# A change to a kernel

A Trainium2 kernel in raw Bass. Each change is traced through the code before it is run; then its result is given, and at the end why.

## The inputs

From the reference program:

~~~python
kernel_name = 'mk_xattn_seq_d4_seqx_r8_dd26f0'
~~~

The reference program's inputs, by name, type and shape:

~~~text
x: float32 [16, 64, 128]
ctx_1024: float32 [16, 64, 128]
itok_BxS_0_255: int32 [16, 64]
mask_BxS2_bf1: bool [16, 64]
L0_xattn_sa_in_w: float32 [384, 128]
L0_xattn_sa_in_b: float32 [384]
L0_xattn_sa_out_w: float32 [128, 128]
L0_xattn_sa_out_b: float32 [128]
L0_xattn_ca_q_w: float32 [128, 128]
L0_xattn_ca_q_b: float32 [128]
L0_xattn_ca_k_w: float32 [128, 128]
L0_xattn_ca_k_b: float32 [128]
L0_xattn_ca_v_w: float32 [128, 128]
L0_xattn_ca_v_b: float32 [128]
L0_xattn_ca_o_w: float32 [128, 128]
L0_xattn_ca_o_b: float32 [128]
L0_xattn_ffn_w1: float32 [512, 128]
L0_xattn_ffn_b1: float32 [512]
L0_xattn_ffn_w2: float32 [128, 512]
L0_xattn_ffn_b2: float32 [128]
L0_xattn_ln1_g: float32 [128]
L0_xattn_ln1_b: float32 [128]
L0_xattn_ln2_g: float32 [128]
L0_xattn_ln2_b: float32 [128]
L0_xattn_ln3_g: float32 [128]
L0_xattn_ln3_b: float32 [128]
L1_xattn_W_state: float32 [128, 128]
L1_xattn_b_state: float32 [128]
L1_xattn_W_token: float32 [128, 128]
L1_xattn_b_token: float32 [128]
L1_xattn_W_out: float32 [128, 128]
L1_xattn_b_out: float32 [128]
L1_xattn_W_upd: float32 [256, 128]
L1_xattn_b_upd: float32 [128]
L1_xattn_ln_gamma: float32 [128]
L1_xattn_ln_beta: float32 [128]
L2_xattn_Wq: float32 [128, 128]
L2_xattn_bq: float32 [128]
L2_xattn_Wk: float32 [128, 128]
L2_xattn_bk: float32 [128]
L2_xattn_Wv: float32 [128, 128]
L2_xattn_bv: float32 [128]
L2_xattn_W1: float32 [512, 128]
L2_xattn_b1: float32 [512]
L2_xattn_W2: float32 [128, 512]
L2_xattn_b2: float32 [128]
L2_xattn_ln_g: float32 [128]
L2_xattn_ln_b: float32 [128]
L3_xattn_gamma_q: float32 [128]
L3_xattn_gamma_kv: float32 [128]
L3_xattn_Wq: float32 [128, 128]
L3_xattn_Wk: float32 [128, 128]
L3_xattn_Wv: float32 [128, 128]
L3_xattn_Wo: float32 [128, 128]
~~~

## The kernel

This version passes the check below. Parts that the changes do not touch are left out, as marked.

~~~python
import concourse.bass as bass
from concourse import mybir
from contextlib import ExitStack
B, T, D, H, DH = 16, 64, 128, 16, 8
TOK = B * T
G = 4
GB = B // G
GT = GB * T
NJ = GT // 128
R = 4
HH = H // R
STRIDE = 4
K16 = T // STRIDE
F_CHUNKS = 4
# ... lines 15 to 29 left out
        "l3_gq", "l3_gk", "f_b1_0", "f_b1_1", "f_b1_2", "f_b1_3", "g_b1_0", "g_b1_1", "g_b1_2", "g_b1_3"]
SMALL = {"head": (0, 4), "sel": (4, 4), "key": (8, 4), "half_head": (12, 32), "half_head_key": (44, 32), "pos": (76, 2)}
SMALL_N = 78
PATTERNS = ["halves", "later", "earlier"]
ATT = ["sa", "ca", "l1", "l2", "l3"]
MASKS = {"l1": 1, "l2": 2, "l3": 2}
# ... lines 36 to 43 stand in the diff
X_OF = {"x0": 0, "x1": 1, "x2": 0, "x3": 1, "x4": 0, "x5": 1, "x6": 0}
X_FROM = {"x1": "sa", "x2": "ca", "x3": "f", "x4": "l1", "x5": "l2"}
X_IN = {"sa": "x0", "ca": "x1", "f": "x2", "l1": "x3", "l2": "x4", "g": "x5", "l3": "x6"}
X_OUT = {"sa": "x1", "ca": "x2", "f": "x3", "l1": "x4", "l2": "x5"}
OWN = {"q": ["q_kept"], "m": ["m_row"], "av": ["divide"], "flip": ["attT"], "z": ["scale"], "flip_x": ["ln"],
       "h": ["gelu"], "y": ["x6"], "ms": ["floor"], "out": ["fin"], "k": ["k_kept"], "v": ["v_even", "v_odd"],
       "weights": ["weights_kept"], "ctx_rows": ["ctx_normed"]}
def turn_readers(k):
    step, name, g, i = k
    if step == "s":
        return [("max", name, g, 0)]
# ... lines 55 to 60 stand in the diff
    def add(engine, cost, step, name="", g=0, i=0, after=()):
        after = [k + (0,) * (4 - len(k)) for k in after]
        jobs[step, name, g, i] = (engine, cost * SLOW if engine == "pe" else cost, after)
        return (step, name, g, i)
    groups = range(G)
    for n, (name, t) in enumerate((("x", 4), ("w1", 4.5), ("cols", 4.5), ("small", 5), ("patterns", 7), ("ctx", 9), ("w2", 12),
                                   ("w3", 16), ("rest", 19))):
        add(f"load{n}", t, "load", name)
    def load(name):
        return ("load", name, 0, 0)
    w = [None] * 5
    for i, (cost, kept, after) in enumerate(((2.6, .6, [load("w2")]), (2., .6, [load("w3")]), (.8, .3, [load("w3")]),
                                             (3., .7, []), (.3, .5, []))):
        before = {2: [w[0]], 3: [w[2]], 4: [w[3]]}.get(i, [])
        x = add("pe", cost, "weights", "", W_BANK[i], i, after=after + before)
        w[i] = add("dve", kept, "weights_kept", "", W_BANK[i], i, after=[x])
    ones = add("pool", 2.5, "ones")
# ... lines 78 to 86 stand in the diff
    cms = add("act", 4., "ctx_ms", after=[load("rest")])
    crs = add("pool", 1.9, "ctx_rs", after=[cms])
    ctx_scaled = add("dve", 1.2, "ctx_scale", after=[crs])
    for g in groups:
        k = add("pe", .35, "ctx_rows", "", g, after=[ctx_scaled])
        add("act", .3, "ctx_normed", "", g, after=[k])
    for name in ATT:
        for g in groups:
            after = [load("w1"), load("x")] if name == "sa" else [load("w2"), load("ctx")]
# ... lines 96 to 105 stand in the diff
    for g in groups:
# ... lines 107 to 114 stand in the diff
                stacked.append(patterns)
# ... lines 116 to 122 stand in the diff
                s = add("pe", {"ca": .5, "l2": 1.8, "l1": 1.5}.get(name, 1.2), "s", name, g, after=stacked)
# ... lines 124 to 131 stand in the diff
                if name == "l3":
                    p = add("dve", 1.2, "square", name, g, i, after=[p])
                k = [add("pe", .75, "av", name, g, i, after=[p, ("v_even", name, g)] + k
                         + ([("v_odd", name, g)] if name != "ca" else []))]
            k = add("dve", .8, "divide", name, g, after=k)
            k = add("pe", .35, "flip", name, g, after=[k])
            return add("act", .4, "attT", name, g, after=[k])
        def norm(name, k):
# ... lines 140 to 143 left out
            k = add("dve", .42, "scale", name, g, after=[k])
            k = add("pe", .35, "flip_x", name, g, after=[k])
            return add("act", .45, "ln", name, g, after=[k])
        def hidden(name, k):
            for i in range(2):
                h = add("pe", .9, "h", name, g, i, after=[k])
                k = add("act", .95, "gelu", name, g, i, after=[h] + (bands + [cms] if name == "f" else []))
            return k
        k = norm("sa", attention("sa", k))
        k = norm("ca", attention("ca", k))
        k = norm("f", hidden("f", k))
        k = norm("l1", attention("l1", k))
        k = norm("l2", attention("l2", k))
        k = hidden("g", k)
        k = add("pe", 1.8, "y", "g", g, after=[k])
        k = add("dve", .48, "x6", "g", g, after=[k])
        k = attention("l3", k)
        k = add("pe", 1.1, "out", "", g, after=[k])
        k = add("act", .4, "fin", "", g, after=[k])
        add("sp", .7, "store", "", g, after=[k])
    users = {}
    for k, (_, _, after) in jobs.items():
        for x in after:
            users.setdefault(x, []).append(k)
    def way(k):
        if k not in tail:
            tail[k] = jobs[k][1] + HOP + max([way(u) for u in users.get(k, [])], default=0)
# ... lines 171 to 174 left out
    while waiting:
        best = None
        for k in ready:
# ... lines 178 to 182 left out
            if step in OWN and g in own and not (step == "av" and i):
                need += [x for x in own_readers(own[g]) if x in jobs]
            if step == "exp":
                u = ts.index(("t", name, g, 0))
                if u >= P_SLOTS:
                    before = ts[u - P_SLOTS]
                    need.append(("av",) + before[1:3] + (P_UNITS[before[1]] - 1,))
# ... lines 190 to 200 left out
        engine, cost, _ = jobs[k]
# ... lines 202 to 208 left out
        ready |= {u for u in users.get(k, []) if u in waiting and all(x in end for x in jobs[u][2])}
        if k[0] in ("s", "t"):
            turns.append(k)
        if k[0] == "t":
            ts.append(k)
        if k[0] in OWN:
# ... lines 215 to 224 left out
for k_ in ORDER:
    SEEN[k_[0]] = NTH[k_] = SEEN.get(k_[0], 0) + 1
TURN = [k_ for k_ in ORDER if k_[0] in ("s", "t")]
T_ORDER = [k_ for k_ in ORDER if k_[0] == "t"]
def nth(step, name="", g=0, i=0):
    return NTH[step, name, g, i]
def nth_all(step, name=""):
    return max(n for k, n in NTH.items() if k[:2] == (step, name))
def nth_of_layer(step, name, g, i=0):
    return sum(k[:2] == (step, name) and n <= NTH[step, name, g, i] for k, n in NTH.items())
def own_before(step, name, g, i=0):
    mine = [k for k in ORDER if k[0] in OWN and k[2] == g and not (k[0] == "av" and k[3])]
# ... lines 237 to 241 left out
def last_av(t):
    return ("av",) + t[1:3] + (P_UNITS[t[1]] - 1,)
def build(nc, a, out):
    F, BF = mybir.dt.float32, mybir.dt.bfloat16
    ALU, ACT, AX = mybir.AluOpType, mybir.ActivationFunctionType, mybir.AxisListType
    ctx = ExitStack()
    with ctx:
        def sb(name, shape, dt=F):
            return ctx.enter_context(nc.sbuf_tensor(f"{name}_sb", shape, dt))
        sems = {}
        def sem(name):
            if name not in sems:
                sems[name] = ctx.enter_context(nc.semaphore(name))
            return sems[name]
# ... lines 256 to 259 left out
        def col(n):
            return V[:, COLS.index(n):COLS.index(n) + 1]
        x_buf = [sb("xa", [128, TOK]), sb("xb", [128, TOK])]
        ctxT = sb("ctxT", [128, TOK])
        ctxN = sb("ctxN", [128, TOK])
        cn = sb("cn", [128, B // 2, 128])
        hid = sb("hid", [128, F_CHUNKS, TOK])
# ... lines 267 to 280 stand in the diff
        m_row = sb("m_row", [128, G, GT], BF)
        rden = sb("rden", [128, G, NJ, H])
        var = sb("var", [128, G, NJ])
        vare = sb("vare", [128, G, NJ])
        rstd = sb("rstd", [128, G, NJ])
# ... lines 286 to 294 left out
        small = sb("small", [128, SMALL_N])
        pat = sb("pat", [128, len(PATTERNS), 2, 64])
        patb = sb("patb", [128, len(PATTERNS), 2, 64], BF)
        sel = sb("sel", [128, HH, 64], BF)
        sel_ca = sb("sel_ca", [128, K16, HH], BF)
        km_u8 = sb("km_u8", [128, TOK], mybir.dt.uint8)
        km = sb("km", [128, TOK], BF)
        band = sb("band", [128, 2, TOK], BF)
# ... lines 303 to 305 left out
        floor = sb("floor", [128, G, NJ])
        bank = [ctx.enter_context(nc.psum_tensor(f"bank{g}", [128, 512], F)) for g in range(G)]
        score = ctx.enter_context(nc.psum_tensor("score", [128, 4, 512], F))
        def const(n):
            a0, w = SMALL[n]
            return small[:, a0:a0 + w]
        def pattern(n):
            return patb[:, PATTERNS.index(n), :, :]
        def X(x):
            return x_buf[X_OF[x]]
        def tok(g):
# ... lines 317 to 326 stand in the diff
            sp.dma_start(x_buf[0][:, tok(0)], a["xT"][:, tok(0)]).then_inc(sem("x_first"), 16)
            sp.dma_start(W[:, 0:FIRST_MATS, :], a["mats"][:, 0:FIRST_MATS, :]).then_inc(sem("w1_loaded"), 16)
            sp.dma_start(V[:], a["cols"]).then_inc(sem("v_loaded"), 16)
            sp.dma_start(small[:], a["small"]).then_inc(sem("small_loaded"), 16)
            sp.dma_start(x_buf[0][:, GT:TOK], a["xT"][:, GT:TOK]).then_inc(sem("x_loaded"), 16)
            sp.dma_start(pat[:].rearrange("p a h n -> p (a h n)"), a["patterns"]).then_inc(sem("pat_loaded"), 16)
            sp.dma_start(ctxT[:], a["ctxT"]).then_inc(sem("ctx_loaded"), 16)
            sp.dma_start(W[:, FIRST_MATS:NEXT_MATS, :], a["mats"][:, FIRST_MATS:NEXT_MATS, :]
                         ).then_inc(sem("w2_loaded"), 16)
# ... lines 336 to 342 stand in the diff
                    sp.dma_start(out[g * GT:(g + 1) * GT, :].rearrange("(j p) d -> p j d", p=128),
                                 fin[:, g, :].rearrange("p (j d) -> p j d", j=NJ)).then_inc(sem("stored"), 16)
            sp.wait_ge(sem("stored"), 16 * G)
        @block.tensor
        def _(pe):
            def take(step, name, g, i=0):
                for reader, n in own_before(step, name, g, i):
                    pe.wait_ge(sem(reader), n)
                return bank[g]
# ... lines 352 to 356 left out
            def mm_onto(o, l, r, start):
                return pe.matmul(o, l, r, start=start, stop=True, skip_group_check=True)
            def x_ready(name, g):
# ... lines 360 to 362 left out
                elif x == "x6":
                    pe.wait_ge(sem("x6"), nth("x6", "g", g))
                else:
                    pe.wait_ge(sem("ln"), nth("ln", X_FROM[x], g))
            def weights(i):
                o = take("weights", "", W_BANK[i], i)
                if i == 0:
                    pe.wait_ge(sem("w1_loaded"), 16)
                    pe.wait_ge(sem("w2_loaded"), 16)
                    for c, n in enumerate(["sa_o", "ca_o", "l1_updT"]):
# ... lines 373 to 380 left out
                elif i == 2:
                    pe.wait_ge(sem("weights_kept"), nth("weights_kept", "", W_BANK[0], 0))
                    pe.wait_ge(sem("v_loaded"), 16)
                    last = mm(o[:, 0:128], mat("l1_outT"), WC[:, WC_OF["l1_upd"], :])
                elif i == 3:
                    pe.wait_ge(sem("weights_kept"), nth("weights_kept", "", W_BANK[2], 2))
                    for name, terms in (("sa", [("sa_vb", WC[:, 0, :]), ("sa_ob", mat("center"))]),
                                        ("ca", [("ca_vb", WC[:, 1, :]), ("ca_ob", mat("center"))]),
                                        ("f", [("f_b2", mat("center"))]),
                                        ("l1", [("l1_tb", WC[:, 8, :]), ("l1_ob", WC[:, WC_OF["l1_upd"], :]),
                                                ("l1_ub", mat("center"))]),
                                        ("l2", [("l2_vb", mat("center"))])):
                        c = ROW_OF[name]
                        for n, (b, m) in enumerate(terms):
                            last = mm(o[:, c:c + 1], m, col(b), start=n == 0, stop=n == len(terms) - 1)
# ... lines 396 to 402 left out
            def source(name, g):
                if name == "sa":
# ... lines 405 to 408 left out
                if name == "l3":
# ... lines 410 to 419 left out
                src = source(name, g)
                for j in range(NJ):
                    t = g * GT + j * 128
                    last = mm(o[:, j * 128:(j + 1) * 128], src[:, t:t + 128], mat(f"{name}_v"))
                last.then_inc(sem("v"), 1)
# ... lines 425 to 431 stand in the diff
                elif name == "l2":
                    pe.wait_ge(sem("patterns"), 1)
                masks = MASKS.get(name, 0)
                width = 64 if name == "ca" else GT
                for j in range(NJ):
                    for n in range(masks + 1):
                        for x in range(2):
                            for r in range(R):
# ... lines 440 to 447 stand in the diff
                                    t = (g * GB + b) * T
                                    mm_onto(oh, ones[rows_of(r, 1), 0:T],
                                            km[rows_of(r, 1), t:t + T].unsqueeze(1).to_broadcast([1, HH, T]), start=True)
                                else:
                                    mm_onto(oh, pattern("halves")[rows_of(r), n, :],
                                            pattern("later")[rows_of(r), n, :].unsqueeze(1).to_broadcast([32, HH, T]),
# ... lines 454 to 458 left out
                pe.wait_ge(sem("ones_ready"), 1)
                for j in range(NJ):
                    last = pe.transpose(o[:, j * 128:(j + 1) * 128],
                                        m_part[:, g, j, :, :].rearrange("p r c -> p (r c)"), identb[:, :])
                last.then_inc(sem("m"), 1)
# ... lines 464 to 483 stand in the diff
                                stat = km[rows_of(r, 1), t:t + T]
                                mov = ones[rows_of(r, 1), :].rearrange("p (h q) -> p h q", h=HH)
                            else:
# ... lines 487 to 505 stand in the diff
                if i == 0:
                    take("av", name, g)
                    pe.wait_ge(sem("v_even"), nth("v_even", name, g))
                    if name != "ca":
                        pe.wait_ge(sem("v_odd"), nth("v_odd", name, g))
                ready = "square" if name == "l3" else "exp"
                pe.wait_ge(sem(ready), nth(ready, name, g, i))
                ve = v_ext[VALUES[name]]
                if name == "ca":
                    p = probs[:, slot, 0:512].rearrange("p (x a j q) -> p x a j q", x=2, a=2, j=NJ)
                    for j in range(NJ):
                        for a_ in range(2):
                            for hf in range(2):
                                for x in range(2):
                                    c = 64 * x + 32 * hf
                                    last = mm(bank[g][c:c + 32, j * 144 + a_ * 72:j * 144 + a_ * 72 + 72],
                                              p[:, x, a_, j, 32 * hf:32 * hf + 32],
                                              ve[:, x, g * NJ + j, 8 * a_:8 * a_ + 8, :].rearrange("p h n -> p (h n)"))
                else:
                    p = probs[:, slot, :].rearrange("p (j x a h q) -> p j x a h q", j=NJ, x=2, a=2, h=HH)
                    for a_ in range(2):
                        for h in range(HH):
                            for hf in range(2):
                                for x in range(2):
                                    c = 64 * x + 32 * hf
                                    o = bank[g][c:c + 32, i * 144 + a_ * 72:i * 144 + a_ * 72 + 72]
                                    last = mm(o.rearrange("p (e h n) -> p e h n", e=2, h=HH)[:, :, h, :],
                                              p[:, i, x, a_, h, 32 * hf:32 * hf + 32],
                                              ve[:, x, g * NJ + i, 8 * a_ + h:8 * a_ + 8:HH, :])
                last.then_inc(sem("av"), 1)
            def flip(step, name, g, signal):
# ... lines 537 to 541 left out
            def centred(name, g):
                bank_ = take("z", name, g)
                if name == "f":
                    pe.wait_ge(sem("gelu"), nth("gelu", "f", g, 1))
                else:
                    pe.wait_ge(sem("attT"), nth("attT", name, g))
                pe.wait_ge(sem("weights_kept"), 5)
                pe.wait_ge(sem("ones_ready"), 1)
                res = WC[:, WC_OF["l1_res"], :] if name == "l1" else mat("center")
                bias = rows[:, ROW_OF[name] * 128:(ROW_OF[name] + 1) * 128]
                mm(bank_[:, 0:GT].rearrange("p (j d) -> p j d", j=NJ), ones_row[:, :],
                   bias.unsqueeze(1).to_broadcast([3, NJ, 128]))
                w = mat("center") if name == "l2" else None if name == "f" else WC[:, WC_OF[name], :]
                for j in range(NJ):
                    t = slice(g * GT + j * 128, g * GT + (j + 1) * 128)
                    terms = [(X(X_IN[name])[:, t], res)]
                    if name == "f":
                        terms += [(hid[:, c, t], WC[:, WC_OF["f"] + c, :]) for c in range(F_CHUNKS)]
                    else:
                        terms.append((attT[:, g, j * 128:(j + 1) * 128], w))
# ... lines 562 to 571 left out
            for step, name, g, i in ORDER:
# ... lines 573 to 584 left out
                elif step == "q":
                    x_ready(name, g)
                    pe.wait_ge(sem("w1_loaded" if name == "sa" else "w2_loaded"), 16)
                    if name == "l3":
# ... lines 589 to 597 left out
                elif step == "av":
                    attend(name, g, i)
                elif step == "flip":
                    flip("flip", name, g, "divide")
                elif step == "z":
                    centred(name, g)
                elif step == "flip_x":
                    flip("flip_x", name, g, "scale")
                elif step == "h":
                    hidden(name, g, i)
                elif step == "y":
                    o = take("y", "g", g)
                    pe.wait_ge(sem("gelu"), nth("gelu", "g", g, 1))
                    for c in range(F_CHUNKS):
                        last = mm(o[:, 0:GT], mat(f"g_w2_{c}"), hid[:, c, tok(g)], start=c == 0,
                                  stop=c == F_CHUNKS - 1)
                    last.then_inc(sem("y"), 1)
                elif step == "ms":
                    o = take("ms", name, g)
# ... lines 617 to 620 left out
                    last.then_inc(sem("ms"), 1)
                elif step == "out":
                    o = take("out", "", g)
                    pe.wait_ge(sem("attT"), nth("attT", "l3", g))
                    for j in range(NJ):
                        oj = o[:, j * 128:(j + 1) * 128]
                        mm(oj, X("x6")[:, g * GT + j * 128:g * GT + (j + 1) * 128], mat("ident"), stop=False)
                        last = mm(oj, attT[:, g, j * 128:(j + 1) * 128], mat("l3_o"), start=False)
                    last.then_inc(sem("out"), 1)
        @block.scalar
# ... lines 631 to 638 stand in the diff
                for f in range(2):
                    dst = v_ext[VALUES[name]][64 * f:64 * f + 64, 1, g * NJ:(g + 1) * NJ, :, :].rearrange(
                        "p j (a e h) n -> p (j a) e h n", e=2, h=HH)
                    last = act.activation(dst[:, :, 1 - f, :, 0:DH],
                                          src[:, :, 1 - f, :].rearrange("p c (h n) -> p c h n", n=DH), ACT.Copy)
                last.then_inc(sem("v_odd"), 1)
            def exps(name, g, i):
                u = T_ORDER.index(("t", name, g, 0))
                act.wait_ge(sem("t"), nth("t", name, g))
                if u >= P_SLOTS:
                    act.wait_ge(sem("av"), nth(*last_av(T_ORDER[u - P_SLOTS])))
                if name == "ca":
                    src = score[:, :, :].rearrange("p a (j n) -> p (a j) n", j=NJ)[:, :, 0:T]
                    dst = probs[:, u % P_SLOTS, 0:8 * T].rearrange("p (c q) -> p c q", q=T)
                else:
                    src = score[:, :, i * GT:(i + 1) * GT]
                    dst = probs[:, u % P_SLOTS, i * 4 * GT:(i + 1) * 4 * GT].rearrange("p (a n) -> p a n", a=4)
                if name == "l3":
                    act.activation(dst, src, ACT.Relu).then_inc(sem("exp"), 1)
                else:
                    act.activation(dst, src, ACT.Exp, scale=SCALE).then_inc(sem("exp"), 1)
            act.wait_ge(sem("v_loaded"), 16)
            for step, name, g, i in ORDER:
                if step == "q_kept":
                    act.wait_ge(sem("q"), nth("q", name, g))
                    if name == "l3":
                        last = act.activation(q_kept[:, g, :], bank[g][:, 0:GT], ACT.Copy)
                    else:
# ... lines 667 to 672 stand in the diff
                    act.wait_ge(sem("cn_loaded"), 16)
                    for n in range(B // 2):
                        last = act.activation(ctx_sq[:, n, :], cn[:, n, :], ACT.Square,
                                              scale=D ** -0.5, accum_out=cms[:, n:n + 1])
                    last.then_inc(sem("ctx_ms"), 1)
                elif step == "ctx_normed":
                    act.wait_ge(sem("ctx_rows"), nth("ctx_rows", g=g))
                    act.activation(ctxN[:, tok(g)], bank[g][:, 0:GT], ACT.Copy).then_inc(sem("ctx_normed"), 1)
                elif step == "m_row":
                    act.wait_ge(sem("m"), nth("m", name, g))
                    act.activation(m_row[:, g, :], bank[g][:, 0:GT // 2].bitcast(BF), ACT.Copy
                                   ).then_inc(sem("m_row"), 1)
                elif step == "exp":
                    exps(name, g, i)
                elif step == "attT":
                    act.wait_ge(sem("flip"), nth("flip", name, g))
                    act.activation(attT[:, g, :], bank[g][:, 0:GT], ACT.Copy).then_inc(sem("attT"), 1)
                elif step == "var":
                    act.wait_ge(sem("z"), nth("z", name, g))
                    for j in range(NJ):
                        last = act.activation(att[:, g, j, :], bank[g][:, j * 128:(j + 1) * 128], ACT.Square,
                                              scale=D ** -0.5, accum_out=var[:, g, j:j + 1])
                    last.then_inc(sem("var"), 1)
                elif step == "ln":
                    act.wait_ge(sem("flip_x"), nth("flip_x", name, g))
                    act.activation(X(X_OUT[name])[:, tok(g)], bank[g][:, 0:GT], ACT.Identity,
                                   bias=col(f"{name}_lb"), scale=col(f"{name}_lg")).then_inc(sem("ln"), 1)
                elif step == "gelu":
# ... lines 701 to 703 left out
                    for c in range(2):
                        cc = 2 * i + c
                        last = act.activation(hid[:, cc, tok(g)], bank[g][:, c * GT:(c + 1) * GT], ACT.Gelu,
                                              bias=col(f"{name}_b1_{cc}"), scale=1.0)
                    last.then_inc(sem("gelu"), 1)
                elif step == "x_sq":
                    act.wait_ge(sem("x6"), nth("x6", "g", g))
                    act.activation(x_sq[:, g, :], X("x6")[:, tok(g)], ACT.Square, scale=D ** -0.5
                                   ).then_inc(sem("x_sq"), 1)
                elif step == "fin":
                    act.wait_ge(sem("out"), nth("out", "", g))
                    act.activation(fin[:, g, :], bank[g][:, 0:GT], ACT.Copy).then_inc(sem("fin"), 1)
        @block.vector
        def _(dve):
            def weights_kept(i):
                dve.wait_ge(sem("weights"), nth("weights", "", W_BANK[i], i))
                o = bank[W_BANK[i]]
# ... lines 721 to 724 left out
                elif i == 3:
                    dve.tensor_copy(row_part[:, 0, :], o[:, 0:5]).then_inc(sem("row_part"), 1)
                    dve.wait_ge(sem("row_part"), 1)
                    dve.tensor_tensor(row_rest[:], o[:, 0:5], row_part[:, 0, :], ALU.subtract).then_inc(sem("row_part"), 1)
                    dve.wait_ge(sem("row_part"), 2)
                    dve.tensor_copy(row_part[:, 1, :], row_rest[:]).then_inc(sem("row_part"), 1)
                    dve.wait_ge(sem("row_part"), 3)
                    last = dve.tensor_tensor(row_part[:, 2, :], row_rest[:], row_part[:, 1, :], ALU.subtract)
# ... lines 733 to 761 stand in the diff
                    src = bank[g][64 * x:64 * x + 64, 0:256].rearrange("p (c e n) -> p c e n", e=2, n=HH * DH)
                    for f in range(2):
                        e = (f + x) % 2
                        dst = v_ext[VALUES[name]][64 * f:64 * f + 64, x, g * NJ:(g + 1) * NJ, :, :].rearrange(
                            "p j (a e h) n -> p (j a) e h n", e=2, h=HH)[:, :, e, :, 0:DH]
                        v = src[:, :, e, :].rearrange("p c (h n) -> p c h n", n=DH)
                        if name == "ca":
                            last = dve.tensor_tensor(dst, v, const("key")[64 * x:64 * x + 64, :].unsqueeze(1).unsqueeze(3)
                                                     .to_broadcast([64, 2 * NJ, HH, DH]), ALU.mult)
                        else:
                            last = dve.tensor_copy(dst, v)
                last.then_inc(sem("v_even"), 1)
            def band_half(i):
                dve.wait_ge(sem("idx_loaded"), 16)
                dve.wait_ge(sem("small_loaded"), 16)
                pos = const("pos")[:, i:i + 1]
# ... lines 778 to 784 stand in the diff
                dve.tensor_scalar(band[:, i, :], dist, 1.0, -BIG, ALU.is_gt, ALU.mult).then_inc(sem("band"), 1)
            def maxima(name, g):
                dve.wait_ge(sem("s"), nth("s", name, g))
                o = m_col[:, g, :, :, :]
                if name == "ca":
                    src = score[:, :, :].rearrange("p r (j n) -> p (r j) n", j=NJ)[:, :, 0:T].rearrange(
                        "p c (k h) -> p c h k", h=HH)
                    o = o.rearrange("p r j h -> p (r j) h")
                else:
                    src = score[:, :, :].rearrange("p r (c k) -> p (r c) k", k=T)
                    o = o.rearrange("p r j h -> p (r j h)")
                dve.tensor_reduce(o, src, AX.X, ALU.max).then_inc(sem("max"), 1)
            def max_parts(name, g):
# ... lines 798 to 800 left out
                dve.tensor_scalar(m_part[:, g, :, :, 0:HH], src, -1.0, None, ALU.mult).then_inc(sem("max_hi"), 1)
                dve.wait_ge(sem("max_hi"), nth("max_parts", name, g))
                dve.tensor_tensor(m_part[:, g, :, :, HH:2 * HH], src, m_part[:, g, :, :, 0:HH], ALU.add
                                  ).then_inc(sem("max_parts"), 1)
            def divide(name, g):
                src = bank[g][:, 0:NJ * 144].rearrange("p (h n) -> p h n", n=DH + 1)
                rd = rden[:, g, :, :].rearrange("p j h -> p (j h)")
                dve.wait_ge(sem("av"), nth("av", name, g, P_UNITS[name] - 1))
                den = src[:, :, DH]
                if name == "l3":
                    dve.wait_ge(sem("floor"), nth("floor", name, g))
                    dve.tensor_tensor(rden[:, g, :, :], den.rearrange("p (j h) -> p j h", j=NJ),
                                      floor[:, g, :].unsqueeze(2).to_broadcast([128, NJ, H]),
                                      ALU.max).then_inc(sem("den_floored"), 1)
                    dve.wait_ge(sem("den_floored"), nth_of_layer("divide", name, g))
                    den = rd
                dve.reciprocal(rd, den).then_inc(sem("rden"), 1)
                dve.wait_ge(sem("rden"), nth("divide", name, g))
                dve.tensor_tensor(att[:, g, :, :].rearrange("p j (h n) -> p (j h) n", n=DH), src[:, :, 0:DH],
                                  rd.unsqueeze(2).to_broadcast([128, NJ * H, DH]), ALU.mult
                                  ).then_inc(sem("divide"), 1)
# ... lines 822 to 829 stand in the diff
                    dve.wait_ge(sem("km_loaded"), 16)
                    dve.tensor_scalar(km[:], km_u8[:], -1.0, KEY_BIG, ALU.add, ALU.mult).then_inc(sem("key_mask"), 1)
                elif step == "band":
                    band_half(i)
                elif step == "gammas":
                    dve.wait_ge(sem("w3_loaded"), 16)
                    dve.wait_ge(sem("v_loaded"), 16)
                    for n, c in (("l3_q", "l3_gq"), ("l3_k", "l3_gk"), ("l3_v", "l3_gk")):
                        last = dve.tensor_scalar(mat(n), mat(n), col(c), None, ALU.mult)
                    last.then_inc(sem("gammas"), 1)
                elif step == "ctx_scale":
                    dve.wait_ge(sem("ctx_rs"), 1)
                    dve.tensor_tensor(cn[:], cn[:], crs[:].unsqueeze(2).to_broadcast([128, B // 2, 128]), ALU.mult
# ... lines 843 to 847 left out
                elif step == "divide":
                    divide(name, g)
                elif step == "scale":
                    dve.wait_ge(sem("rstd"), nth("rstd", name, g))
                    dve.tensor_tensor(att[:, g, :, :], bank[g][:, 0:GT].rearrange("p (j d) -> p j d", j=NJ),
                                      rstd[:, g, :].unsqueeze(2).to_broadcast([128, NJ, 128]), ALU.mult
                                      ).then_inc(sem("scale"), 1)
                elif step == "x6":
                    dve.wait_ge(sem("y"), nth("y", "g", g))
                    dve.scalar_tensor_tensor(X("x6")[:, tok(g)], bank[g][:, 0:GT], col("g_b2"), X("x5")[:, tok(g)],
                                             ALU.add, ALU.add).then_inc(sem("x6"), 1)
                elif step == "floor":
                    dve.wait_ge(sem("ms"), nth("ms", name, g))
                    dve.tensor_scalar(floor[:, g, :], bank[g][:, 0:NJ], EPS_DEN / SCALE ** 2,
                                      EPS_RMS * EPS_DEN / SCALE ** 2, ALU.mult, ALU.add).then_inc(sem("floor"), 1)
                elif step == "square":
# ... lines 864 to 866 left out
                    dve.tensor_tensor(p, p, p, ALU.mult).then_inc(sem("square"), 1)
        @block.gpsimd
        def _(pool):
            pool.memset(half[:], -0.5).then_inc(sem("half_ready"), 1)
            for step, name, g, i in ORDER:
# ... lines 872 to 878 left out
                elif step == "sel":
                    pool.wait_ge(sem("small_loaded"), 16)
                    pool.tensor_copy(sel[:], const("sel").unsqueeze(2).to_broadcast([128, HH, 64])).then_inc(sem("sel"), 1)
                    pool.tensor_copy(sel_ca[:], const("sel").unsqueeze(1).to_broadcast([128, K16, HH])
                                     ).then_inc(sem("sel"), 1)
# ... lines 884 to 887 left out
                elif step == "v_base":
                    ve = v_ext[VALUES[name]]
                    pool.wait_ge(sem("small_loaded"), 16)
                    pool.memset(ve[:], 0.0).then_inc(sem("v_zero"), 1)
                    pool.wait_ge(sem("v_zero"), nth("v_base", name))
                    mask = const("half_head_key" if name == "ca" else "half_head").rearrange("p (x h) -> p x h", x=2)
                    pool.tensor_copy(ve[:, :, :, :, DH], mask.unsqueeze(2).to_broadcast([128, 2, G * NJ, H])
                                     ).then_inc(sem("v_base"), 1)
# ... lines 896 to 908 left out
def constants():
# ... lines 910 to 923 left out
    small = np.zeros((128, SMALL_N), np.float32)
# ... lines 925 to 930 left out
def kernel(**inp):
# ... lines 932 to 974 left out
    small, patterns = constants()
# ... lines 976 to 994 left out
~~~

## The check

Each version is built for the chip and then run in the instruction-level simulator with its race detector on. The run must end, and the outputs must be finite and agree with the reference within bounds. A version can fail by a data race, a semaphore race, a deadlock, NaN or inf, wrong values, a read of memory that it has not written, or a refusal by the build. The simulator fills memory that was never written with NaN and refuses most reads of bytes that still belong to an earlier tile.

## Change 1, to the kernel above

~~~diff
--- before.py
+++ after.py
@@ -36,8 +36,10 @@
 P_UNITS = {"sa": NJ, "ca": 1, "l1": NJ, "l2": NJ, "l3": NJ}
 P_SLOTS = 3
 KEYS = {"sa": 0, "l1": 1, "l2": 2, "l3": 0}
-VALUES = {"sa": 0, "ca": 1, "l1": 2, "l2": 3, "l3": 0}
-N_KEYS, N_VALUES = 3, 4
+VALUES = {"sa": 0, "ca": 1, "l1": 2, "l2": 0, "l3": 2}
+V_BEFORE = {"l2": "sa", "l3": "l1"}
+HEADS = {"sa": 0, "l1": 1, "l2": 0}
+N_KEYS, N_HEADS, N_VALUES = 3, 2, 3
 WC_OF = {"sa": 0, "ca": 1, "l1_upd": 2, "l1_res": 3, "f": 4, "l1": 8}
 ROW_OF = {"sa": 0, "ca": 1, "f": 2, "l1": 3, "l2": 4}
 W_BANK = {0: 3, 1: 2, 2: 3, 3: 3, 4: 3}
@@ -55,6 +57,8 @@
     return [("exp", name, g, x) for x in range(P_UNITS[name])]
 def own_readers(k):
     step, name, g, i = k
+    if step == "k" and name == "ca":
+        return [("k_heads", name, g, 0)]
     return [(r,) + k[1:] for r in OWN[step]] if step != "av" else [("divide", name, g, 0)]
 def timetable():
     jobs, tail = {}, {}
@@ -78,9 +82,9 @@
     consts = add("pool", 1.5, "sel", after=[load("small")])
     patterns = add("pool", 1.5, "patterns", after=[load("patterns")])
     v_base = {}
-    for n, name in enumerate(("sa", "ca", "l1", "l2")):
+    for name in ("sa", "ca", "l1"):
         v_base[name] = [add("pool", 3.2 if name != "ca" else .6, "v_base", name, after=[load("small")])]
-    v_base["l3"] = []
+    v_base["l2"] = v_base["l3"] = []
     km = add("dve", 1.3, "key_mask", after=[load("rest")])
     bands = [add("dve", 2.8, "band", i=i, after=[load("rest"), load("small")]) for i in range(2)]
     add("dve", 1., "gammas", after=[load("w3")])
@@ -96,10 +100,15 @@
             k_free, v_free = [], []
             if name == "l3":
                 after = [("ctx_normed", "", g), ("gammas", "")]
-                k_free, v_free = [("t", "sa", g)], [("av", "sa", g, NJ - 1)]
-            k = add("pe", .6, "k", name, g, after=after)
-            add("dve", .45 if name == "ca" else 1.2, "k_kept", name, g, after=[k, load("small"), load("cols")] + k_free)
-            v = add("pe", .5, "v", name, g, after=after)
+                k_free, v_free = [("t", "sa", g)], [("av", "l1", g, NJ - 1)]
+            if name == "l2":
+                k_free, v_free = [("s", "sa", g)], [("av", "sa", g, NJ - 1)]
+            k = add("pe", .6, "k", name, g, after=after + k_free)
+            if name != "ca":
+                k = add("act", .42, "k_kept", name, g, after=[k, load("cols")] + k_free)
+            if name != "l3":
+                add("dve", .45 if name == "ca" else 1.25, "k_heads", name, g, after=[k, load("small"), load("cols")])
+            v = add("pe", .5, "v", name, g, after=after + v_free)
             add("dve", 1.2 if name == "ca" else .6, "v_even", name, g, after=[v] + v_base[name] + v_free)
             if name != "ca":
                 add("act", .6, "v_odd", name, g, after=[v] + v_base[name] + v_free)
@@ -107,8 +116,9 @@
         k = load("x")
         def attention(name, k):
             k = add("pe", .6, "q", name, g, after=[k, load("w2" if name != "sa" else "w1")])
-            kept = add("act", .45, "q_kept", name, g, after=[k, load("cols")])
-            stacked = [kept, ("k_kept", name, g, 0)]
+            kept = [add("act", .42, "q_kept", name, g, after=[k, load("cols")])]
+            heads = [add("dve", 1.25, "q_heads", name, g, after=kept + [load("small")])] if name != "ca" else []
+            stacked = kept + [("k_heads", name, g, 0)] if name != "l3" else heads + [("k_kept", name, g, 0)]
             if name == "l1":
                 stacked += [km, ones]
             if name == "l2":
@@ -116,7 +126,7 @@
             if name == "l3":
                 stacked += bands + [patterns]
                 sq = add("act", .35, "x_sq", name, g, after=[("x6", "g", g)])
-                ms = add("pe", .2, "ms", name, g, after=[sq, kept])
+                ms = add("pe", .2, "ms", name, g, after=[sq] + kept)
                 floored = [add("dve", .2, "floor", name, g, after=[ms])]
             else:
                 floored = []
@@ -124,8 +134,10 @@
                 k = add("dve", .7 if name == "ca" else 2.25, "max", name, g, after=[s])
                 k = add("dve", .4, "max_parts", name, g, after=[k, ones])
                 k = add("pe", .3, "m", name, g, after=[k, ones])
-                stacked = [add("act", .4, "m_row", name, g, after=[k]), consts]
-            t = add("pe", {"ca": .5, "l1": 1.8, "l2": 2.}.get(name, 1.6), "t", name, g, after=stacked)
+                stacked = [add("act", .4, "m_row", name, g, after=[k]), consts] + heads
+                if name != "ca":
+                    stacked.append(("k_kept", name, g, 0))
+            t = add("pe", {"ca": .5, "l1": 1.9, "l2": 2.1}.get(name, 1.7), "t", name, g, after=stacked)
             k = floored
             for i in range(P_UNITS[name]):
                 p = add("act", .65 if name == "ca" else 1.05, "exp", name, g, i, after=[t])
@@ -267,14 +279,16 @@
         ctx_sq = hid[:, 0, :].rearrange("p (n d) -> p n d", d=128)
         x_sq = hid[:, 0, :].rearrange("p (g n) -> p g n", g=G)
         q_kept = sb("q_kept", [128, G, GT])
-        k_kept = [sb(f"k_kept{i}", [128, G, HH, GT]) for i in range(N_KEYS)]
+        q_heads = sb("q_heads", [128, G, HH, GT])
+        k_kept = [sb(f"k_kept{i}", [128, G, GT]) for i in range(N_KEYS)]
+        k_heads = [sb(f"k_heads{i}", [128, G, HH, GT]) for i in range(N_HEADS)]
         kc_kept = sb("kc_kept", [128, G, GT])
         v_ext = [sb(f"v_ext{i}", [128, 2, G * NJ, H, DH + 1]) for i in range(N_VALUES)]
         probs = sb("probs", [128, P_SLOTS, NJ * 4 * GT])
         attT = sb("attT", [128, G, GT])
         fin = attT
         att = sb("att", [128, G, NJ, 128])
-        idx = sb("idx", [128, TOK], mybir.dt.int32)
+        idx = hid[:, 2, :].bitcast(mybir.dt.int32)
         dist = hid[:, 1, :]
         m_col = sb("m_col", [128, G, R, NJ, HH])
         m_part = sb("m_part", [128, G, NJ, R, 32], BF)
@@ -317,10 +331,8 @@
             return slice(g * GT, (g + 1) * GT)
         def rows_of(r, n=32):
             return slice(32 * r, 32 * r + n)
-        def key_columns(name, g, b, r):
-            if name == "ca":
-                return kc_kept[rows_of(r), g, b * T:(b + 1) * T]
-            return k_kept[KEYS[name]][rows_of(r), g, :, b * T:(b + 1) * T]
+        def of_batch(b):
+            return slice(b * T, (b + 1) * T)
         block = ctx.enter_context(nc.Block())
         @block.sync
         def _(sp):
@@ -336,7 +348,7 @@
             sp.dma_start(W[:, NEXT_MATS:, :], a["mats"][:, NEXT_MATS:, :]).then_inc(sem("w3_loaded"), 16)
             sp.dma_start(cn[:], a["ctx"].rearrange("(n p) d -> p n d", p=128)).then_inc(sem("cn_loaded"), 16)
             sp.dma_start(km_u8[:], a["key_mask"].to_broadcast([128, TOK])).then_inc(sem("km_loaded"), 16)
-            sp.dma_start(idx[:], a["idx"].to_broadcast([128, TOK])).then_inc(sem("idx_loaded"), 16)
+            sp.dma_start(idx, a["idx"].to_broadcast([128, TOK])).then_inc(sem("idx_loaded"), 16)
             for step, name, g, i in ORDER:
                 if step == "store":
                     sp.wait_ge(sem("fin"), nth("fin", "", g))
@@ -425,7 +437,7 @@
             def scores(name, g):
                 take_turn("s", name, g)
                 pe.wait_ge(sem("q_kept"), nth("q_kept", name, g))
-                pe.wait_ge(sem("k_kept"), nth("k_kept", name, g))
+                pe.wait_ge(sem("k_heads"), nth("k_heads", name, g))
                 if name == "l1":
                     pe.wait_ge(sem("key_mask"), 1)
                     pe.wait_ge(sem("ones_ready"), 1)
@@ -440,8 +452,9 @@
                                 o = score[64 * x:64 * x + 64, r, j * GT:j * GT + width]
                                 b = 2 * j + x
                                 if n == masks:
-                                    last = mm_onto(o, q_kept[rows_of(r), g, b * T:(b + 1) * T],
-                                                   key_columns(name, g, b, r), start=not masks)
+                                    k = (kc_kept[rows_of(r), g, of_batch(b)] if name == "ca"
+                                         else k_heads[HEADS[name]][rows_of(r), g, :, of_batch(b)])
+                                    last = mm_onto(o, q_kept[rows_of(r), g, of_batch(b)], k, start=not masks)
                                     continue
                                 oh = o.rearrange("p (h k) -> p h k", h=HH)
                                 if name == "l1":
@@ -464,20 +477,21 @@
             def scores_t(name, g):
                 take_turn("t", name, g)
                 if name == "l3":
-                    pe.wait_ge(sem("q_kept"), nth("q_kept", name, g))
-                    pe.wait_ge(sem("k_kept"), nth("k_kept", name, g))
                     pe.wait_ge(sem("patterns"), 1)
                     pe.wait_ge(sem("band"), 2)
                 else:
                     pe.wait_ge(sem("m_row"), nth("m_row", name, g))
                     pe.wait_ge(sem("sel"), 2)
+                if name != "ca":
+                    pe.wait_ge(sem("q_heads"), nth("q_heads", name, g))
+                    pe.wait_ge(sem("k_kept"), nth("k_kept", name, g))
                 masks = MASKS.get(name, 0)
                 tiles = [(x, r) for x in range(2) for r in range(R)]
-                for j in range(NJ):
-                    def place(x, r):
-                        c = 64 * ((r + x) % 2)
-                        return score[c:c + 64, 2 * x + r // 2, j * GT:(j + 1) * GT].rearrange("p (h q) -> p h q", h=HH)
-                    for n in range(masks):
+                def place(x, r):
+                    c = 64 * ((r + x) % 2)
+                    return score[c:c + 64, 2 * x + r // 2, :].rearrange("p (j h q) -> p j h q", j=NJ, h=HH)
+                for n in range(masks):
+                    for j in range(NJ):
                         for x, r in tiles:
                             t = (g * GB + 2 * j + x) * T
                             if name == "l1":
@@ -487,19 +501,23 @@
                                 stat = pattern("halves")[rows_of(r), n, :]
                                 mov = (pattern("earlier")[rows_of(r), n, :] if name == "l2"
                                        else band[rows_of(r), n, t:t + T]).unsqueeze(1).to_broadcast([32, HH, T])
-                            mm_onto(place(x, r), stat, mov, start=n == 0)
+                            mm_onto(place(x, r)[:, j, :, :], stat, mov, start=n == 0 and j == 0)
+                if name != "l3":
                     for h in range(1 if name == "ca" else HH):
-                        if name != "l3":
-                            for x, r in tiles:
-                                q = (2 * j + x) * T
-                                stat = (sel_ca[rows_of(r, 8), :, :].rearrange("p k h -> p (k h)") if name == "ca"
-                                        else sel[rows_of(r, 8), h, :])
-                                mm_onto(place(x, r)[:, h, :], stat, m_row[rows_of(r, 8), g, q:q + T], start=not masks)
                         for x, r in tiles:
-                            b = 2 * j + x
-                            k = key_columns(name, g, b, r)
-                            last = mm_onto(place(x, r)[:, h, :], k if name == "ca" else k[:, h, :],
-                                           q_kept[rows_of(r), g, b * T:(b + 1) * T], start=False)
+                            stat = (sel_ca[rows_of(r, 8), :, :].rearrange("p k h -> p (k h)") if name == "ca"
+                                    else sel[rows_of(r, 8), h, :])
+                            m = m_row[rows_of(r, 8), g, :].rearrange("p (j x q) -> p j x q", j=NJ, x=2)[:, :, x, :]
+                            mm_onto(place(x, r)[:, :, h, :], stat, m, start=not masks and h == 0)
+                for j in range(NJ):
+                    for x, r in tiles:
+                        b = 2 * j + x
+                        if name == "ca":
+                            last = mm_onto(place(x, r)[:, j, 0, :], kc_kept[rows_of(r), g, of_batch(b)],
+                                           q_kept[rows_of(r), g, of_batch(b)], start=False)
+                        else:
+                            last = mm_onto(place(x, r)[:, j, :, :], k_kept[KEYS[name]][rows_of(r), g, of_batch(b)],
+                                           q_heads[rows_of(r), g, :, of_batch(b)], start=False)
                 last.then_inc(sem("t"), 1)
             def attend(name, g, i):
                 slot = T_ORDER.index(("t", name, g, 0)) % P_SLOTS
@@ -631,8 +649,8 @@
         def _(act):
             def value_half(name, g):
                 act.wait_ge(sem("v"), nth("v", name, g))
-                if name == "l3":
-                    act.wait_ge(sem("av"), nth("av", "sa", g, NJ - 1))
+                if name in V_BEFORE:
+                    act.wait_ge(sem("av"), nth("av", V_BEFORE[name], g, NJ - 1))
                 else:
                     act.wait_ge(sem("v_base"), nth("v_base", name))
                 src = bank[g][64:128, 0:256].rearrange("p (c e n) -> p c e n", e=2, n=HH * DH)
@@ -667,6 +685,15 @@
                         last = act.activation(q_kept[:, g, :], bank[g][:, 0:GT], ACT.Identity,
                                               bias=col(f"{name}_qb"), scale=1.0)
                     last.then_inc(sem("q_kept"), 1)
+                elif step == "k_kept":
+                    act.wait_ge(sem("k"), nth("k", name, g))
+                    dst = k_kept[KEYS[name]][:, g, :]
+                    if name == "l3":
+                        act.wait_ge(sem("t"), nth("t", "sa", g))
+                        last = act.activation(dst, bank[g][:, 0:GT], ACT.Copy)
+                    else:
+                        last = act.activation(dst, bank[g][:, 0:GT], ACT.Identity, bias=col(f"{name}_kb"), scale=1.0)
+                    last.then_inc(sem("k_kept"), 1)
                 elif step == "v_odd":
                     value_half(name, g)
                 elif step == "ctx_ms":
@@ -733,29 +760,33 @@
                 else:
                     last = dve.tensor_copy(rows[:], o[0:3, 0:320].bitcast(BF))
                 last.then_inc(sem("weights_kept"), 1)
-            def keys_kept(name, g):
-                dve.wait_ge(sem("k"), nth("k", name, g))
+            def keys_by_head(name, g):
                 dve.wait_ge(sem("small_loaded"), 16)
-                dve.wait_ge(sem("v_loaded"), 16)
                 if name == "ca":
+                    dve.wait_ge(sem("k"), nth("k", name, g))
+                    dve.wait_ge(sem("v_loaded"), 16)
                     k = bank[g][:, 0:GT].rearrange("p (x c) -> p x c", c=STRIDE)
                     dve.scalar_tensor_tensor(kc_kept[:, g, :].rearrange("p (x c) -> p x c", c=STRIDE), k, col("ca_kb"),
                                              const("head").unsqueeze(1).to_broadcast([128, GT // STRIDE, STRIDE]),
-                                             ALU.add, ALU.mult).then_inc(sem("k_kept"), 1)
+                                             ALU.add, ALU.mult).then_inc(sem("k_heads"), 1)
                     return
-                k = bank[g][:, 0:GT].unsqueeze(1).to_broadcast([128, HH, GT])
-                mask = const("head").unsqueeze(2).to_broadcast([128, HH, GT])
-                o = k_kept[KEYS[name]][:, g, :, :]
-                if name == "l3":
-                    dve.wait_ge(sem("t"), nth("t", "sa", g))
-                    last = dve.tensor_tensor(o, k, mask, ALU.mult)
-                else:
-                    last = dve.scalar_tensor_tensor(o, k, col(f"{name}_kb"), mask, ALU.add, ALU.mult)
-                last.then_inc(sem("k_kept"), 1)
+                if name == "l2":
+                    dve.wait_ge(sem("s"), nth("s", "sa", g))
+                dve.wait_ge(sem("k_kept"), nth("k_kept", name, g))
+                dve.tensor_tensor(k_heads[HEADS[name]][:, g, :, :],
+                                  k_kept[KEYS[name]][:, g, :].unsqueeze(1).to_broadcast([128, HH, GT]),
+                                  const("head").unsqueeze(2).to_broadcast([128, HH, GT]), ALU.mult
+                                  ).then_inc(sem("k_heads"), 1)
+            def queries_by_head(name, g):
+                dve.wait_ge(sem("q_kept"), nth("q_kept", name, g))
+                dve.wait_ge(sem("small_loaded"), 16)
+                last = dve.tensor_tensor(q_heads[:, g, :, :], q_kept[:, g, :].unsqueeze(1).to_broadcast([128, HH, GT]),
+                                         const("head").unsqueeze(2).to_broadcast([128, HH, GT]), ALU.mult)
+                last.then_inc(sem("q_heads"), 1)
             def value_half(name, g):
                 dve.wait_ge(sem("v"), nth("v", name, g))
-                if name == "l3":
-                    dve.wait_ge(sem("av"), nth("av", "sa", g, NJ - 1))
+                if name in V_BEFORE:
+                    dve.wait_ge(sem("av"), nth("av", V_BEFORE[name], g, NJ - 1))
                 else:
                     dve.wait_ge(sem("v_base"), nth("v_base", name))
                 for x in range(2) if name == "ca" else (0,):
@@ -778,7 +809,7 @@
                 n = 2 * (nth("band", i=i) - 1)
                 if n:
                     dve.wait_ge(sem("band"), 1)
-                dve.tensor_scalar(dist, idx[:], pos, None, ALU.subtract).then_inc(sem("distance"), 1)
+                dve.tensor_scalar(dist, idx, pos, None, ALU.subtract).then_inc(sem("distance"), 1)
                 dve.wait_ge(sem("distance"), n + 1)
                 dve.tensor_tensor(dist, dist, dist, ALU.mult).then_inc(sem("distance"), 1)
                 dve.wait_ge(sem("distance"), n + 2)
@@ -822,8 +853,10 @@
             for step, name, g, i in ORDER:
                 if step == "weights_kept":
                     weights_kept(i)
-                elif step == "k_kept":
-                    keys_kept(name, g)
+                elif step == "k_heads":
+                    keys_by_head(name, g)
+                elif step == "q_heads":
+                    queries_by_head(name, g)
                 elif step == "v_even":
                     value_half(name, g)
                 elif step == "key_mask":
~~~

### Trace

1. The hunks in order.
 - Tables: VALUES puts l2 in slot 0 and l3 in slot 2; V_BEFORE and HEADS are new; N_HEADS=2, N_VALUES=3.
 - `own_readers`: bank owner `k` of ca is released by `k_heads`.
 - `timetable`: v_base only for sa, ca, l1; `k_kept` moves to act; `k_heads` and `q_heads` are added on dve; `kept` becomes a list; t gains `heads` and `k_kept`.
 - Buffers: q_heads, smaller k_kept, k_heads[2]; idx becomes a view of hid[:, 2, :].
 - `of_batch` replaces `key_columns`; the sync DMA writes `idx`.
 - `scores`: waits on k_heads. `scores_t`: waits, loop order, start flags and operands change.
 - act: V_BEFORE waits and the k_kept step. dve: keys_by_head, queries_by_head, V_BEFORE, dispatch.

2. Space per partition: GT=256, G=4, HH=4, NJ=2. The old k_kept took 3·16384 = 49152 bytes. The new set is 16384 (q_heads) + 3·4096 + 2·16384 = 61440. One v_ext of 2·8·16·9·4 = 9216 and idx of 4096 go away. The net is 61440 − 49152 − 9216 − 4096 = −1024 bytes, so no growth.

3. Timetable expressions. `stacked = kept + [...] if name != "l3" else heads + [...]` parses as two whole alternatives, each a fresh list, so later `+=` does not disturb `kept`. l3 has no k_heads job, and none is named for it: scores exist only for the other four. For ca, `k` stays the PE job and `k_heads` depends on it; no ("k_kept","ca") key exists. `own_readers` therefore returns `k_heads` for ca. The rest of the body of `own_before` is left out; the printed scheduler line calls `own_readers`, but that rest cannot be checked for a direct use of OWN.

4. Does each wait in the code have an edge in the jobs? q_heads waits q_kept and small: `kept + [load("small")]`. k_heads of l2 waits s of sa: its k job has `after + k_free` with ("s","sa",g). k_kept of l3 waits t of sa: listed. v of l2 and l3 carries v_free. t waits q_heads and k_kept: both are in stacked. Each engine follows ORDER, built with a job ready only when `all(x in end ...)`, so these waits form no cycle. Could a bank be held by a k whose k_kept must wait for t of sa, while m of sa needs that bank? The k job now also waits on k_free, so it does not take the bank early; v likewise waits on v_free.

5. Semaphore counts. k_kept is incremented only by act, once per sa, l1, l2, l3 job, and `nth` counts just those. k_heads is incremented only by dve, once on the ca branch or once on the other. q_heads is dve only. No semaphore has two incrementing engines.

6. Bank g reads. For sa, k lands in bank[g][:, 0:256]; only act reads it, and OWN["k"] is k_kept. The dve k_heads reads SBUF, so release of the bank without k_heads is right. For ca, dve reads the bank with its own wait on `k`.

7. Reuse of k_kept[0] by l3. Old readers are t of sa on PE and k_heads of sa on dve. act waits `nth("t", "sa", g)`. t of sa follows s of sa through max and m_row, and s waited on k_heads, so the dve read is also covered.

8. Reuse of k_heads[0] by l2. The sole reader is s of sa for that g, and dve waits `sem("s"), nth("s", "sa", g)`. HEADS l1=1 is used once.

9. q_heads between layers, sa to l1. dve waits q_kept of l1 g, act waited q of l1, and q follows ln, z, attT, divide, av, exp and t of the earlier layers in that group. The old PE read is finished. q_kept's new dve reader is closed likewise, because t waits on q_heads before the layer can end. In l3, t no longer waits on q_kept, yet it does not read q_kept either; its moving operand is q_heads.

10. v_ext. Slot 0 for l2: `act.wait_ge(sem("av"), nth("av", "sa", g, 1))`, with the same wait on dve. Slot 2 for l3 waits on l1. The non-ca layouts are identical: v_even writes x=0 at e=f, v_odd writes x=1 at e=1−f. Thus zeros and the DH column left by pool for sa and l1 suit l2 and l3. ca keeps slot 1 with its key mask. pool's base write reaches l2 through v_even of sa and av of sa. No stale cell of a different pattern remains.

11. idx inside hid chunk 2. The DMA writes it and dve waits idx_loaded before `tensor_scalar(dist, idx, ...)`. ctx_sq uses chunk 0 and dist chunk 1. The next writer is gelu f, i=1 (cc=2,3). The jobs put `bands + [cms]` before it, and h of i=1 follows gelu of i=0, so in each group chunk 1 is overwritten first. The act waits at lines 701 to 703 are left out; chunk 1 already needed a wait for both bands, because dist is read by the band instruction. The last read of idx precedes that instruction through `distance`. Any wait for both bands covers chunk 2. The bitcast keeps 4 bytes per element.

12. Start flags in scores_t. Tile (x,r) lies at bank 2x + r//2, half (r+x)%2: (0,0) bank 0 low, (0,1) bank 0 high, (1,0) bank 2 high, (1,3) bank 3 low. Eight tiles fill eight bank halves, so none shares a quadrant.
 l2: n=0, j=0 has start True and clears both quadrants over all 512 columns, writing columns 0..255. n=0, j=1 has start False and finds clear bits, so it overwrites columns 256..511. n=1 adds to both. As the Trainium skill's PSUM page says, a start clears bits over the whole 2 KiB bank on the quadrants written, and a later matmul overwrites where bits are clear. The sel matmuls use start False, then k adds.
 sa: h=0 start True writes 0..63 and 256..319; h=1,2,3 overwrite cleared columns; then keys add at j=0 and j=1. No later start wipes anything.
 ca: h=0 only, and the keys add at [:, j, 0, :]. The untouched columns are not read, since exps takes `[:, :, 0:T]`.
 l3: two masks for each j, no m, then keys. Complete.

13. Operands. m is viewed as (j x q) and picks x: for j=1, x=1 it gives columns 192..255, equal to the old (2j+x)·T. Shapes: stat [8,64], moving [8,2,64], output [64,2,64]. Keys: stat [32,64], moving [32,4,64], output [64,4,64] within one bank. Both start at partition 32r. Masking q per head instead of k gives the same sum over a head's 8 rows; the other rows multiply finite keys by zero. The bias is added in act with `{name}_kb`, and act waits v_loaded at its top; l3 has none, as before.

14. dve neighbours. Both tensor_tensor inputs of k_heads and q_heads start at partition 0, so the two-quadrant warning does not apply. k_heads waits k_kept from act, and the following PE reads wait on the dve semaphore. Neither new instruction reads an output of its dve neighbour.

15. Weighing. No fault is found. The riskiest new accesses are the overwrites by start False after one clear, closed by `start=n == 0 and j == 0` and `start=not masks and h == 0`, and idx in hid, resting on the unseen band wait that dist already requires. Forecast: the version should pass.

Verdict before the run: it passes the check (chance of passing: 88 in 100).

### Result

The version passed the check. It also gave the right result on a Trainium2 chip.

## Why change 1 passed

A near version failed with a data race:

~~~text
PsumBankConflict: PSUM bank conflict (core 0): DVE READ(bank0) and the earlier Activation READ(bank0) both use PSUM bank 0, partitions 0-31, and nothing orders them: the earlier instruction is Activation instruction #1 and engine DVE is only synchronized with Activation instructions through #0.
Prior Instruction I-3867 : ACT Activation wait:S[k]>=1 out=[dt.float32@k_kept0_sb_set:[[1024, 128], [1, 256]]] in=[dt.float32@bank0_set:[[512, 128], [1, 256]], dt.float32@V_sb_set+1:[[38, 128], [1, 1]], 1, 0] func=ActivationFunctionType.Identity  update:S[k_kept]++1
[cut]
~~~

From that version to this one (the hunks that bear on the fault; 3 others are left out):

~~~diff
--- before.py
+++ after.py
@@ -48,6 +48,6 @@
 X_IN = {"sa": "x0", "ca": "x1", "f": "x2", "l1": "x3", "l2": "x4", "g": "x5", "l3": "x6"}
 X_OUT = {"sa": "x1", "ca": "x2", "f": "x3", "l1": "x4", "l2": "x5"}
-OWN = {"q": ["q_kept", "q_heads"], "m": ["m_row"], "av": ["divide"], "flip": ["attT"], "z": ["scale"], "flip_x": ["ln"],
-       "h": ["gelu"], "y": ["x6"], "ms": ["floor"], "out": ["fin"], "k": ["k_kept", "k_heads"], "v": ["v_even", "v_odd"],
+OWN = {"q": ["q_kept"], "m": ["m_row"], "av": ["divide"], "flip": ["attT"], "z": ["scale"], "flip_x": ["ln"],
+       "h": ["gelu"], "y": ["x6"], "ms": ["floor"], "out": ["fin"], "k": ["k_kept"], "v": ["v_even", "v_odd"],
        "weights": ["weights_kept"], "ctx_rows": ["ctx_normed"]}
 def turn_readers(k):
@@ -103,8 +105,8 @@
                 k_free, v_free = [("s", "sa", g)], [("av", "sa", g, NJ - 1)]
             k = add("pe", .6, "k", name, g, after=after + k_free)
+            if name != "ca":
+                k = add("act", .42, "k_kept", name, g, after=[k, load("cols")] + k_free)
             if name != "l3":
-                add("dve", .45 if name == "ca" else 1.28, "k_heads", name, g, after=[k, load("small"), load("cols")])
-            if name != "ca":
-                add("act", .42, "k_kept", name, g, after=[k, load("cols")] + k_free)
+                add("dve", .45 if name == "ca" else 1.25, "k_heads", name, g, after=[k, load("small"), load("cols")])
             v = add("pe", .5, "v", name, g, after=after + v_free)
             add("dve", 1.2 if name == "ca" else .6, "v_even", name, g, after=[v] + v_base[name] + v_free)
@@ -115,6 +117,6 @@
         def attention(name, k):
             k = add("pe", .6, "q", name, g, after=[k, load("w2" if name != "sa" else "w1")])
-            kept = [add("act", .42, "q_kept", name, g, after=[k, load("cols")])] if name != "l3" else []
-            heads = [add("dve", 1.28, "q_heads", name, g, after=[k, load("cols"), load("small")])] if name != "ca" else []
+            kept = [add("act", .42, "q_kept", name, g, after=[k, load("cols")])]
+            heads = [add("dve", 1.25, "q_heads", name, g, after=kept + [load("small")])] if name != "ca" else []
             stacked = kept + [("k_heads", name, g, 0)] if name != "l3" else heads + [("k_kept", name, g, 0)]
             if name == "l1":
@@ -756,8 +762,8 @@
                 last.then_inc(sem("weights_kept"), 1)
             def keys_by_head(name, g):
-                dve.wait_ge(sem("k"), nth("k", name, g))
                 dve.wait_ge(sem("small_loaded"), 16)
-                dve.wait_ge(sem("v_loaded"), 16)
                 if name == "ca":
+                    dve.wait_ge(sem("k"), nth("k", name, g))
+                    dve.wait_ge(sem("v_loaded"), 16)
                     k = bank[g][:, 0:GT].rearrange("p (x c) -> p x c", c=STRIDE)
                     dve.scalar_tensor_tensor(kc_kept[:, g, :].rearrange("p (x c) -> p x c", c=STRIDE), k, col("ca_kb"),
@@ -767,18 +773,14 @@
                 if name == "l2":
                     dve.wait_ge(sem("s"), nth("s", "sa", g))
-                dve.scalar_tensor_tensor(k_heads[HEADS[name]][:, g, :, :],
-                                         bank[g][:, 0:GT].unsqueeze(1).to_broadcast([128, HH, GT]), col(f"{name}_kb"),
-                                         const("head").unsqueeze(2).to_broadcast([128, HH, GT]),
-                                         ALU.add, ALU.mult).then_inc(sem("k_heads"), 1)
+                dve.wait_ge(sem("k_kept"), nth("k_kept", name, g))
+                dve.tensor_tensor(k_heads[HEADS[name]][:, g, :, :],
+                                  k_kept[KEYS[name]][:, g, :].unsqueeze(1).to_broadcast([128, HH, GT]),
+                                  const("head").unsqueeze(2).to_broadcast([128, HH, GT]), ALU.mult
+                                  ).then_inc(sem("k_heads"), 1)
             def queries_by_head(name, g):
-                dve.wait_ge(sem("q"), nth("q", name, g))
+                dve.wait_ge(sem("q_kept"), nth("q_kept", name, g))
                 dve.wait_ge(sem("small_loaded"), 16)
-                dve.wait_ge(sem("v_loaded"), 16)
-                q = bank[g][:, 0:GT].unsqueeze(1).to_broadcast([128, HH, GT])
-                mask = const("head").unsqueeze(2).to_broadcast([128, HH, GT])
-                if name == "l3":
-                    last = dve.tensor_tensor(q_heads[:, g, :, :], q, mask, ALU.mult)
-                else:
-                    last = dve.scalar_tensor_tensor(q_heads[:, g, :, :], q, col(f"{name}_qb"), mask, ALU.add, ALU.mult)
+                last = dve.tensor_tensor(q_heads[:, g, :, :], q_kept[:, g, :].unsqueeze(1).to_broadcast([128, HH, GT]),
+                                         const("head").unsqueeze(2).to_broadcast([128, HH, GT]), ALU.mult)
                 last.then_inc(sem("q_heads"), 1)
             def value_half(name, g):
~~~

The place most open to failure is the second reader of a freshly computed query or key bank. Both `k_kept` on ScalarE and `k_heads` on VectorE need `k`, and both `q_kept` and `q_heads` need `q`.

In the near version `keys_by_head` waited on `k` with `dve.wait_ge(sem("k"), ...)`, but not on `k_kept`, and read `bank[g][:, 0:GT]`, while ScalarE waited on the same `k` and read the same bank. The message shows this: I-3867 reads `bank0` into `k_kept0_sb_set`, a DVE read of bank0, partitions 0-31, conflicts with it, and DVE is synchronized with Activation only through #0. The DVE instruction is not printed; it is likely the `k_heads` read of `sa`, group 0.

The rule is in the message and in the Trainium skill's PSUM page: two engines on one bank and quadrant collide even when both only read.

Here `dve.wait_ge(sem("k_kept"), ...)` precedes a read of `k_kept` in SBUF, and `queries_by_head` waits on `q_kept` and reads `q_kept`. For `ca` there is no ScalarE key copy, so VectorE alone reads that bank. The value halves may still overlap in time, but ScalarE reads partitions 64 to 127 and VectorE 0 to 63 outside `ca`. The printed result says that the chip run was also right.

The trace in hindsight. The forecast was right. Step 6 decided it: only ScalarE reads the key bank outside `ca`, and the new VectorE copy reads SBUF. Step 9 touches the query side but never says that `q_heads` leaves the bank alone, and no step compares the quadrants of `v_even` and `v_odd`. Step 3 left the rest of the body of `own_before` open and step 11 the band wait before gelu; both rested on left-out lines. The run found no fault through either, though it does not show those lines. The sum of minus 1024 bytes in step 2 recounts correctly.

To carry over. When a change gives a PSUM result a second consumer on another engine, check whether both read the same bank and quadrant, even if neither writes; a wait on the first reader or a read of its SBUF copy can separate them.
